# A change to a kernel

A Trainium2 kernel in raw Bass for eight cores. Each change is traced through the code before it is run; then its result is given, and at the end why.

## The inputs

From the reference program:

~~~python
kernel_name = 'mk_seq_postln_d1_jaxref_r8_890d24'
_drawn_inputs = setup_inputs
def setup_inputs(seed: int=0):
    np.random.seed(seed)
    _w = jnp.asarray
    def _L0_attn_setup():
        import jax, jax.numpy as jnp
        import numpy as np
        B, S, HID = (2, 256, 256)
        NH, D_NOPE, D_ROPE, D_Q, D_V, LORA = (16, 128, 64, 192, 128, 64)
        SCALE = D_Q ** (-0.5)
        EPS = 1e-06
        def _rms_norm(x, weight, eps=EPS):
            xf = x.astype(jnp.float32)
            var = jnp.mean(xf * xf, axis=-1, keepdims=True)
            return (weight * (xf * jax.lax.rsqrt(var + eps))).astype(x.dtype)
        def _rotate_half(x):
            half = x.shape[-1] // 2
            return jnp.concatenate([-x[..., half:], x[..., :half]], axis=-1)
        key = jax.random.key(seed)
        ks = jax.random.split(key, 5)
        return {'hidden_states': jax.random.normal(ks[0], (B, S, HID), dtype=jnp.float32), 'Wq': jax.random.normal(ks[1], (NH * D_Q, HID), dtype=jnp.float32) * 0.02, 'Wkva': jax.random.normal(ks[2], (LORA + D_ROPE, HID), dtype=jnp.float32) * 0.02, 'kv_a_norm_weight': jnp.ones((LORA,), dtype=jnp.float32), 'Wkvb': jax.random.normal(ks[3], (NH * (D_NOPE + D_V), LORA), dtype=jnp.float32) * 0.02, 'Wo': jax.random.normal(ks[4], (HID, NH * D_V), dtype=jnp.float32) * 0.02, 'cos': jnp.ones((1, D_ROPE), dtype=jnp.float32), 'sin': jnp.zeros((1, D_ROPE), dtype=jnp.float32)}
    _L0_attn_in = _L0_attn_setup()
    def _L0_ffn_setup():
        import jax, jax.numpy as jnp
        import numpy as np
        DIM_IN = 256
        DIM_HIDDEN = 1024
        key = jax.random.key(seed)
        k_x, k_g, k_u, k_d = jax.random.split(key, 4)
        s_in = 1.0 / np.sqrt(DIM_IN)
        s_hid = 1.0 / np.sqrt(DIM_HIDDEN)
        x = jax.random.normal(k_x, (4, 256, DIM_IN), dtype=jnp.float32)
        w_gate = jax.random.uniform(k_g, (DIM_HIDDEN, DIM_IN), jnp.float32, -s_in, s_in)
        w_up = jax.random.uniform(k_u, (DIM_HIDDEN, DIM_IN), jnp.float32, -s_in, s_in)
        w_down = jax.random.uniform(k_d, (DIM_IN, DIM_HIDDEN), jnp.float32, -s_hid, s_hid)
        return {'x': x, 'w_gate': w_gate, 'w_up': w_up, 'w_down': w_down}
    _L0_ffn_in = _L0_ffn_setup()
    _d = {'L0_attn_hidden_states': _L0_attn_in['hidden_states'], 'L0_attn_Wq': _L0_attn_in['Wq'], 'L0_attn_Wkva': _L0_attn_in['Wkva'], 'L0_attn_kv_a_norm_weight': _L0_attn_in['kv_a_norm_weight'], 'L0_attn_Wkvb': _L0_attn_in['Wkvb'], 'L0_attn_Wo': _L0_attn_in['Wo'], 'L0_attn_cos': _L0_attn_in['cos'], 'L0_attn_sin': _L0_attn_in['sin'], 'L0_ffn_w_gate': _L0_ffn_in['w_gate'], 'L0_ffn_w_up': _L0_ffn_in['w_up'], 'L0_ffn_w_down': _L0_ffn_in['w_down']}
    _x0 = _d['L0_attn_hidden_states']
    _d['L0_attn_hidden_states'] = jax.random.normal(jax.random.fold_in(jax.random.key(seed), 1), (8, 256, 256), dtype=_x0.dtype)
    del _x0
    return _d
def setup_inputs(seed=0):
    import zlib
    import numpy as np
    out = dict(_drawn_inputs(seed))
    spreads = {'L0_attn_kv_a_norm_weight': (1.0, 0.6),
     'L0_attn_cos': (1.0, 0.6),
     'L0_attn_sin': (0.0, 0.8)}
    factors = {'L0_attn_Wq': 8.0}
    for name, (base, spread) in spreads.items():
        noise = np.random.default_rng([zlib.crc32(name.encode()), seed]).standard_normal(out[name].shape)
        drawn = base * np.exp(spread * noise) if base else spread * noise
        out[name] = jnp.asarray(drawn.astype(out[name].dtype))
    for name, factor in factors.items():
        out[name] = (out[name] * factor).astype(out[name].dtype)
    return out
~~~

## The kernel

This version passes the check below. Parts that the changes do not touch are left out, as marked.

~~~python
from contextlib import ExitStack
import numpy as np
import concourse.bass as bass
from concourse import mybir
from concourse.alu_op_type import AluOpType as ALU
F32 = mybir.dt.float32
F32R = mybir.dt.float32r
ACT = mybir.ActivationFunctionType
N_CORES = 8
P = 128
S, HID = 256, 256
NH, NOPE, ROPE, DV, LORA = 16, 128, 64, 128, 64
DQ = NOPE + ROPE
FF = 1024
NT = S // P
NC = HID // P
NP = NH // 2
NJ = FF // P
NL = 4
ND = 2
WF = 2 * 2 * NC * P
A_SLOTS, B_SLOTS, F_SLOTS = 4, 3, 3
PROJECTED = {NP - 2: [0], NP - 1: [1, 2, 3]}
SPLIT_IN = [[], [0], [1], [2], [3], [4], [], []]
FIRST_POOL = 5
TURNED = 4
BY_TOKENS = 4
SCALE = float(DQ) ** -0.5
RMS_EPS = 1e-6
LN_EPS = 1e-5
MASKED = -3.0e38
TOP = 3.4e38
CAUSAL = 3 * P
WA_K, WA_PE, WA = 2 * HID, 2 * HID + 2 * LORA, 2 * HID + 2 * LORA + NC * 2 * ROPE
HALF = ROPE // 2
AT_SIN, AT_NORM, LINE = ROPE, 2 * ROPE, 2 * ROPE + LORA
ROW_SAME, ROW_SWAP, ROW = LORA, LORA + ROPE, LORA + 2 * ROPE
XW = NC * (S + P)
WB_O, WB = 2 * LORA, 2 * LORA + 2 * HID
def layer(nc, xw_in, x_in, line_in, wa, wb, wff, out):
    with ExitStack() as ctx:
        def sb(name, shape, dt=F32):
            return ctx.enter_context(nc.sbuf_tensor(name, shape, dt))
        def pb(name, shape):
            return ctx.enter_context(nc.psum_tensor(name, shape, F32))
        def sem(name):
            return ctx.enter_context(nc.semaphore(name))
        warm = sb("warm", [P, S], F32R)
        ident = sb("ident", [P, P])
# ... lines 50 to 62 left out
        b_hi, b_lo = (sb(f"b_{n}", [P, NP, HID], F32R) for n in ("hi", "lo"))
# ... lines 64 to 67 left out
        xt_hi, xt_lo = (sb(f"xt_{n}", [P, NC, S], F32R) for n in ("hi", "lo"))
        ckv = sb("ckv", [P, NT, P])
        squares = sb("squares", [P, NT, LORA])
        ssq, msq, rms = (sb(n, [P, NT]) for n in ("ssq", "msq", "rms"))
        kt = sb("kt", [P, P])
        kt_hi, kt_lo = (sb(f"kt_{n}", [P, S], F32R) for n in ("hi", "lo"))
        at = sb("at", [P, HID])
        q0 = sb("q0", [P, 2, 2, P])
        q1_hi, q1_lo = (sb(f"q1_{n}", [P, 2, 2, P], F32R) for n in ("hi", "lo"))
        prob = sb("prob", [P, 2, 2, CAUSAL])
        nmax, rowsum, rrow = (sb(n, [P, 2, 2, NT]) for n in ("nmax", "rowsum", "rrow"))
        pt = sb("pt", [P, 2, CAUSAL])
        o_hi, o_lo = (sb(f"o_{n}", [P, NP, S], F32R) for n in ("hi", "lo"))
        x_tok = sb("x_tok", [P, NT, HID])
        stats = sb("stats", [P, NT, 6])
        moments = sb("moments", [P, NT, 2])
        vareps, rstd = sb("vareps", [P, NT]), sb("rstd", [P, NT])
        x1, y = sb("x1", [P, NT, HID]), sb("y", [P, NT, HID])
# ... lines 86 to 91 left out
        s_ps = [pb(f"s_ps{h}", [P, 512]) for h in range(2)]
        t_ps = [pb(f"t_ps{h}", [P, 512]) for h in range(2)]
        o_ps = pb("o_ps", [P, 2, S])
        o_bank = o_ps[:, :, :].rearrange("p h s -> p (h s)")
        early_q_ps = o_ps
        a_ps = pb("a_ps", [P, 512])
        b_ps = pb("b_ps", [P, 512])
# ... lines 99 to 120 left out
        b_done, b_hi_ready, b_lo_ready = sem("b_done"), sem("b_hi_ready"), sem("b_lo_ready")
        at_done, at_ready = sem("at_done"), sem("at_ready")
        q_done, q_act_ready, q_lo_ready = sem("q_done"), sem("q_act_ready"), sem("q_lo_ready")
        s_done, max_ready, exp_ready, rrow_ready, prob_ready, t_done, pt_ready = (
            [sem(f"{n}{h}") for h in range(2)] for n in (
                "s_done", "max_ready", "exp_ready", "rrow_ready", "prob_ready", "t_done", "pt_ready"))
        o_done, o_hi_ready, o_lo_ready = (sem(n) for n in ("o_done", "o_hi_ready", "o_lo_ready"))
# ... lines 128 to 139 left out
        def a_fold(to, s):
            return to[:, :, 2 * s:2 * s + 2, 0:LORA]
        def a_rope(to, s):
            return to[:, :, 2 * s:2 * s + 2, LORA:P]
        def q_bank(s):
            return early_q_ps if s == 1 else q_ps
        def o_of_ps(s):
            return (s_ps[0] if s == NP - 2 else o_bank)[:, 0:S]
        def fold_bank(s):
            return s_ps[0] if s == 1 else a_ps
        def fold_of_ps(s):
            return fold_bank(s)[:, 0:NC * P].rearrange("p (c h l) -> p c h l", c=NC, h=2)
        def rope_of_raw(s):
            return wa_raw[:, s % A_SLOTS, WA_PE:WA].rearrange("p (c h d) -> p c h d", c=NC, h=2)
        def gu_of(parts, g, c, j):
            at = ((j % 2 * 2 + g) * NC + c) * P
            return parts[:, j // 2, at:at + P]
        def four_of(parts, g, c):
            return parts[:, 0:BY_TOKENS // 2, :].rearrange("p i (j g c f) -> p g c i j f", j=2, g=2, c=NC)[:, g, c, :, :, :]
        def unit(j):
            return j - BY_TOKENS + NT
        def chunk_of(parts, n):
            return parts[:, n // 2, n % 2 * (WF // 2):(n % 2 + 1) * (WF // 2)]
        def raw_of(n):
            return ff_raw[:, n // 2 % F_SLOTS, n % 2 * (WF // 2):(n % 2 + 1) * (WF // 2)]
        def dn_of(parts, j):
            return parts[:, NL + j // 4, j % 4 * HID:(j % 4 + 1) * HID]
        block = ctx.enter_context(nc.Block())
        @block.sync
        def _(sp):
            def load_a(s):
                if s >= A_SLOTS:
                    sp.wait_ge(a_done, s - A_SLOTS + 1)
                    sp.wait_ge(pe_lo_ready, s - A_SLOTS + 1)
                sp.dma_start(wa_raw[:, s % A_SLOTS, :], wa[s]).then_inc(wa_loaded[s], 16)
            def load_b(s):
                if s >= B_SLOTS:
                    sp.wait_ge(b_done, s - B_SLOTS + 1)
                sp.dma_start(wb_raw[:, s % B_SLOTS, :], wb[s]).then_inc(wb_loaded[s], 16)
            def load_f(i):
                if i >= F_SLOTS:
                    sp.wait_ge(gu_lo_ready, min(2 * (i - F_SLOTS + 1), FIRST_POOL))
                if i == F_SLOTS + 2:
                    sp.wait_ge(late_lo_ready, 1)
                sp.dma_start(ff_raw[:, i % F_SLOTS, :], wff[i]).then_inc(ff_loaded[i], 16)
            load_a(0)
            sp.dma_start(xw[:, :], xw_in).then_inc(xw_loaded, 16)
            for s in range(1, A_SLOTS):
                load_a(s)
            load_b(0)
            load_b(1)
            load_a(4)
            load_f(0)
            load_a(5)
            load_b(2)
            load_a(6)
            load_f(1)
            load_b(3)
            load_a(7)
            load_b(4)
            load_f(2)
# ... lines 201 to 212 left out
        def _(pe):
            def three(ps, w_hi, w_lo, m_hi, m_lo, start, stop):
                nc.tensor.matmul(ps, w_hi, m_hi, start=start, stop=False)
                nc.tensor.matmul(ps, w_hi, m_lo, start=False, stop=False)
                return nc.tensor.matmul(ps, w_lo, m_hi, start=False, stop=stop)
            def keep_busy(n, ps):
                for _ in range(n):
                    nc.tensor.matmul(ps[:, 0:S], warm[:, 0:P], warm[:, :], start=True, stop=True)
            def fold_a(s):
                pe.wait_ge(wa_loaded[s], 16)
                if s >= 2:
                    pe.wait_ge(a_lo_ready, 1 if s == 2 else s)
                for c in range(NC):
                    for h in range(2):
                        at = (c * 2 + h) * LORA
                        last = nc.tensor.matmul(fold_bank(s)[:, at:at + LORA],
                                                wa_raw[:, s % A_SLOTS, h * HID + c * P:h * HID + (c + 1) * P],
                                                wa_raw[:, s % A_SLOTS, WA_K + h * LORA:WA_K + (h + 1) * LORA],
                                                start=True, stop=True)
                last.then_inc(a_done, 1)
            def fold_turned(s):
                pe.wait_ge(wa_loaded[s], 16)
                for h in range(2):
                    last = nc.tensor.matmul(b_ps[h * LORA:(h + 1) * LORA, HID:2 * HID],
                                            wa_raw[:, s % A_SLOTS, WA_K + h * LORA:WA_K + (h + 1) * LORA],
                                            wa_raw[:, s % A_SLOTS, h * HID:(h + 1) * HID], start=True, stop=True)
                last.then_inc(at_done, 1)
            def turn_fold(s):
                pe.wait_ge(at_ready, s - TURNED + 1)
                pe.wait_ge(a_lo_ready, s)
                for c in range(NC):
                    last = nc.tensor.transpose(a_ps[:, c * P:(c + 1) * P], at[:, c * P:(c + 1) * P], ident[:, :])
                last.then_inc(a_done, 1)
            def queries(s):
                if s >= 2:
                    pe.wait_ge(q_lo_ready, 1 if s == 2 else s)
                pe.wait_ge(a_lo_ready, s + 1)
                pe.wait_ge(pe_lo_ready, s + 1)
                for h in range(2):
                    n = 2 * s + h
                    for c in range(NC):
                        if n == 0:
                            pe.wait_ge(xt_lo_ready[c], 1)
                        last = three(q_bank(s)[:, h, :], a_hi[:, c, n, :], a_lo[:, c, n, :], xt_hi[:, c, :], xt_lo[:, c, :],
                                     c == 0, c == NC - 1)
                last.then_inc(q_done, 1)
            def scores(s):
                pe.wait_ge(q_lo_ready, s + 1)
                i = s % 2
                for h in range(2):
                    if s >= 1:
                        pe.wait_ge(max_ready[h], s)
                    nc.tensor.matmul(s_ps[h][:, 0:P], q0[:, i, h, :], kt[:, :], start=True, stop=True)
                    last = three(s_ps[h][:, P:CAUSAL], q1_hi[:, i, h, :], q1_lo[:, i, h, :], kt_hi[:, :], kt_lo[:, :],
                                 True, True)
                    last.then_inc(s_done[h], 1)
            def transposes(s):
                for h in range(2):
                    if s >= 1:
                        pe.wait_ge(pt_ready[h], s)
                    pe.wait_ge(prob_ready[h], s + 1)
                    for i in range(3):
                        last = nc.tensor.transpose(t_ps[h][:, i * P:(i + 1) * P],
                                                   prob[:, s % 2, h, i * P:(i + 1) * P], ident[:, :])
                    last.then_inc(t_done[h], 1)
            def values(s):
                for h in range(2):
                    pe.wait_ge(pt_ready[h], s + 1)
                if s == NP - 2:
                    pe.wait_ge(max_ready[0], NP)
                elif s >= 1:
                    pe.wait_ge(o_lo_ready, min(s, NP - 2))
                for k in range(NT):
                    cols = slice(0, S) if k == 0 else slice(S, CAUSAL)
                    for h in range(2):
                        last = nc.tensor.matmul(o_of_ps(s)[h * LORA:(h + 1) * LORA, k * P:S], ckv[:, k, 0:LORA],
                                                pt[:, h, cols], start=(k == 0), stop=(k == NT - 1))
                last.then_inc(o_done, 1)
            def fold_b(s):
                pe.wait_ge(wb_loaded[s], 16)
                if s >= 1:
                    pe.wait_ge(b_lo_ready, s)
                for h in range(2):
                    last = nc.tensor.matmul(b_ps[h * LORA:(h + 1) * LORA, 0:HID],
                                            wb_raw[:, s % B_SLOTS, h * LORA:(h + 1) * LORA],
                                            wb_raw[:, s % B_SLOTS, WB_O + h * HID:WB_O + (h + 1) * HID],
                                            start=True, stop=True)
                last.then_inc(b_done, 1)
            def project(pairs, tiles=range(NT)):
                for s in pairs:
                    pe.wait_ge(o_lo_ready, s + 1)
                    pe.wait_ge(b_lo_ready, s + 1)
                    if s == 0:
                        pe.wait_ge(out_seeded, tiles[0] + 1)
                    for t in tiles:
                        cols = slice(t * P, (t + 1) * P)
                        last = three(out_ps[t][:, 0:HID], o_hi[:, s, cols], o_lo[:, s, cols], b_hi[:, s, :],
                                     b_lo[:, s, :], False, s == NP - 1)
                        if s == NP - 1:
                            last.then_inc(out_done, 1)
            def open_sums(ps):
                for t in range(NT):
                    last = nc.tensor.matmul(ps[t][:, 0:HID], warm[:, 0:P], warm[:, :], start=True, stop=False)
                return last
# ... lines 317 to 351 left out
            last.then_inc(kt_done, 1)
            queries(1)
            pe.wait_ge(kt_lo_ready, 1)
            scores(0)
            queries(2)
            fold_a(3)
            scores(1)
            fold_b(0)
            fold_turned(TURNED)
            for s in range(NP):
                transposes(s)
                if s + TURNED < NP:
                    turn_fold(s + TURNED)
                if s == NP - 3:
                    pe.wait_ge(q_lo_ready, NP)
                    open_sums(out_ps).then_inc(out_opened, 1)
                if s + 2 < NP:
                    scores(s + 2)
                if s + 3 < NP:
                    queries(s + 3)
                if s + 1 < NP:
                    fold_b(s + 1)
                if s + TURNED + 1 < NP:
                    fold_turned(s + TURNED + 1)
                project(PROJECTED.get(s, []), [0])
                values(s)
            project(range(4, NP), [0])
            project(range(NP - 1), [1])
            def turn(t):
                pe.wait_ge(x1_ready, t + 1)
                for c in range(NC):
                    last = nc.tensor.transpose(x1t_ps[t][:, c * P:(c + 1) * P], x1[:, t, c * P:(c + 1) * P],
                                               ident[:, :])
                last.then_inc(x1t_done, 1)
            def of_tokens(t, g):
                return slice(t * P, (t + 1) * P), tok_ps[t][g][:, 0:BY_TOKENS * P]
            def by_tokens_hi(t, g, between=None):
                if g == 0:
                    pe.wait_ge(gu_lo_ready, BY_TOKENS)
                    pe.wait_ge(x1t_hi_ready, t + 1)
                tok, ps = of_tokens(t, g)
                for c in range(NC):
                    nc.tensor.matmul(ps, x1t_hi[:, c, tok], four_of(ff_hi, g, c), start=(c == 0), stop=False)
                    if between is not None and c == NC - 1:
                        turn(between)
                    nc.tensor.matmul(ps, x1t_hi[:, c, tok], four_of(ff_lo, g, c), start=False, stop=False)
            def by_tokens_lo(t, g):
                if g == 0:
                    pe.wait_ge(x1t_lo_ready, t + 1)
                tok, ps = of_tokens(t, g)
                for c in range(NC):
                    last = nc.tensor.matmul(ps, x1t_lo[:, c, tok], four_of(ff_hi, g, c), start=False,
                                            stop=(c == NC - 1))
                if g == 1:
                    last.then_inc(gu_done, 1)
# ... lines 407 to 419 left out
            def turn_back():
                pe.wait_ge(h_ready, NT)
                for j in range(BY_TOKENS):
                    for t in range(NT):
                        at = j % 2 * S + t * P
                        last = nc.tensor.transpose(ht_ps[j // 2][:, at:at + P], h_tok[:, t, j * P:(j + 1) * P],
                                                   ident[:, :])
                    if j % 2:
                        last.then_inc(ht_done, 1)
# ... lines 429 to 448 left out
        def _(act):
            def copy(to, of):
                return nc.scalar.activation(to, of, ACT.Copy)
            def fold_hi(s):
                act.wait_ge(a_done, s + 1)
                copy(a_fold(a_hi, s), fold_of_ps(s)).then_inc(a_hi_ready, 1)
            def q_parts(s):
                act.wait_ge(q_done, s + 1)
                copy(q0[:, s % 2, :, :], q_bank(s)[:, :, 0:P])
                copy(q1_hi[:, s % 2, :, :], q_bank(s)[:, :, P:S]).then_inc(q_act_ready, 1)
            def exps(s, h):
                act.wait_ge(max_ready[h], s + 1)
                i = s % 2
                for t, cols in ((0, slice(0, P)), (1, slice(P, CAUSAL))):
                    last = nc.scalar.activation(prob[:, i, h, cols], prob[:, i, h, cols], ACT.Exp,
                                                bias=nmax[:, i, h, t:t + 1], scale=-1.0,
                                                accum_out=rowsum[:, i, h, t:t + 1])
                last.then_inc(exp_ready[h], 1)
            def pt_copy(s):
                act.wait_ge(t_done[0], s + 1)
                copy(pt[:, 0, :], t_ps[0][:, 0:CAUSAL]).then_inc(pt_ready[0], 1)
            def o_high(s):
                act.wait_ge(o_done, s + 1)
                copy(o_hi[:, s, :], o_of_ps(s)).then_inc(o_hi_ready, 1)
            def at_copy(s):
                act.wait_ge(at_done, s - TURNED + 1)
                copy(at[:, :], b_ps[:, HID:2 * HID]).then_inc(at_ready, 1)
            def b_high(s):
                act.wait_ge(b_done, s + 1)
                copy(b_hi[:, s, :], b_ps[:, 0:HID]).then_inc(b_hi_ready, 1)
            def out_seed(t):
                if t == 0:
                    act.wait_ge(x_loaded, 16)
                    act.wait_ge(out_opened, 1)
                copy(out_ps[t][:, 0:HID], x_tok[:, t, :]).then_inc(out_seeded, 1)
            def dn_seed(t):
                if t == 0:
                    act.wait_ge(dn_opened, 1)
                copy(dn_ps[t][:, 0:HID], x1[:, t, :]).then_inc(dn_seeded, 1)
            def gate_up_high(j):
                act.wait_ge(ff_loaded[j // 2], 16)
                copy(chunk_of(ff_hi, j), raw_of(j)).then_inc(gu_hi_ready, 1)
            act.dma_start(line[:, :], line_in).then_inc(line_loaded, 16)
            act.wait_ge(xw_loaded, 16)
            copy(xt_hi[:, 0, :], xt[:, 0, :]).then_inc(xt_hi_ready[0], 1)
            fold_hi(0)
            act.wait_ge(ckv_done, 1)
            for t in range(NT):
                last = nc.scalar.activation(squares[:, t, :], ckv_ps[:, t * P:t * P + LORA], ACT.Square,
# ... lines 498 to 503 left out
            fold_hi(2)
            act.wait_ge(kt_done, 1)
            copy(kt[:, :], kt_ps[:, 0:P])
            copy(kt_hi[:, :], kt_ps[:, 0:S]).then_inc(kt_hi_ready, 1)
            q_parts(1)
            for h in range(2):
                exps(0, h)
            q_parts(2)
            fold_hi(3)
            exps(1, 0)
            at_copy(TURNED)
            b_high(0)
            pt_copy(0)
            exps(1, 1)
            for s in range(NP):
                if s >= 1:
                    pt_copy(s)
                    o_high(s - 1)
                for j in SPLIT_IN[s]:
                    gate_up_high(j)
                if s == NP - 3:
                    for t in range(NT):
                        out_seed(t)
                if s + 2 < NP:
                    exps(s + 2, 0)
                if s == NP - 3:
                    b_high(s + 1)
                if s + 2 < NP:
                    exps(s + 2, 1)
                if s + 3 < NP:
                    q_parts(s + 3)
                if s + 4 < NP:
                    fold_hi(s + 4)
                if s + TURNED + 1 < NP:
                    at_copy(s + TURNED + 1)
                if s + 1 < NP and s != NP - 3:
                    b_high(s + 1)
            o_high(NP - 1)
            for t in range(NT):
                act.wait_ge(x1t_done, t + 1)
                copy(x1t_hi[:, :, t * P:(t + 1) * P], x1t_ps[t][:, 0:NC * P].rearrange("p (c s) -> p c s", c=NC))\
                    .then_inc(x1t_hi_ready, 1)
                act.wait_ge(x1_ready, t + 1)
                dn_seed(t)
            for t in range(NT):
                act.wait_ge(gu_done, t + 1)
                nc.scalar.activation(act_t[:, t, :], tok_ps[t][0][:, 0:BY_TOKENS * P], ACT.Tanh, scale=0.5)\
                    .then_inc(tanh_ready, 1)
            for j in range(BY_TOKENS, NJ + 1):
                if j < NJ:
                    act.wait_ge(gu_done, unit(j) + 1)
                    if j >= BY_TOKENS + 2:
                        act.wait_ge(h_ready, unit(j) - 1)
                    nc.scalar.activation(act_g[:, j % 2, :], gu_ps[j % len(gu_ps)][:, 0:S], ACT.Tanh, scale=0.5)\
                        .then_inc(tanh_ready, 1)
                if j - 1 >= BY_TOKENS:
                    act.wait_ge(h_ready, unit(j))
                    copy(h_hi[:, j - 1, :], h_sum[:, (j - 1) % 2, :]).then_inc(h_hi_ready, 1)
                if j == BY_TOKENS + 1:
                    for k in range(BY_TOKENS // 2):
                        act.wait_ge(ht_done, k + 1)
                        copy(h_hi[:, 2 * k:2 * k + 2, :], ht_ps[k][:, 0:2 * S]).then_inc(ht_hi_ready, 1)
        @block.vector
        def _(dve):
            tt, stt = nc.vector.tensor_tensor, nc.vector.scalar_tensor_tensor
            def low(to, of, high):
                return tt(to, of, high.bitcast(F32), ALU.subtract)
            def fold_lo(s):
                dve.wait_ge(a_hi_ready, s + 1)
                low(a_fold(a_lo, s), fold_of_ps(s), a_fold(a_hi, s)).then_inc(a_lo_ready, 1)
            def q_low(s):
                dve.wait_ge(q_act_ready, s + 1)
                low(q1_lo[:, s % 2, :, :], q_bank(s)[:, :, P:S], q1_hi[:, s % 2, :, :]).then_inc(q_lo_ready, 1)
            def maxima(s, h):
                dve.wait_ge(s_done[h], s + 1)
                if s == 0 and h == 0:
                    dve.wait_ge(mask_ready, 1)
                i = s % 2
                for t, cols in ((0, slice(0, P)), (1, slice(P, CAUSAL))):
                    last = nc.vector.tensor_tensor_reduce(
                        out=prob[:, i, h, cols], in0=s_ps[h][:, cols], in1=mask[:, (1 - t) * P:2 * P], scale=-SCALE,
                        scalar=TOP, op0=ALU.add, op1=ALU.min, accum_out=nmax[:, i, h, t:t + 1])
                last.then_inc(max_ready[h], 1)
            def row_reciprocals(s, h):
                dve.wait_ge(exp_ready[h], s + 1)
                nc.vector.reciprocal(rrow[:, s % 2, h, :], rowsum[:, s % 2, h, :]).then_inc(rrow_ready[h], 1)
            def pt_copy(s):
                dve.wait_ge(t_done[1], s + 1)
                nc.vector.tensor_copy(pt[:, 1, :], t_ps[1][:, 0:CAUSAL]).then_inc(pt_ready[1], 1)
            def o_low(s):
                dve.wait_ge(o_hi_ready, s + 1)
                low(o_lo[:, s, :], o_of_ps(s), o_hi[:, s, :]).then_inc(o_lo_ready, 1)
            def b_low(s):
                dve.wait_ge(b_hi_ready, s + 1)
                low(b_lo[:, s, :], b_ps[:, 0:HID], b_hi[:, s, :]).then_inc(b_lo_ready, 1)
            def gate_up_low(j):
                dve.wait_ge(gu_hi_ready, j + 1)
                low(chunk_of(ff_lo, j), raw_of(j), chunk_of(ff_hi, j)).then_inc(gu_lo_ready, 1)
            def moments_of(i, ps, done, t):
                dve.wait_ge(done, t + 1)
                nc.vector.bn_stats(stats[:, t, :], ps[t][:, 0:HID]).then_inc(stats_ready, 1)
                dve.wait_ge(stats_ready, i * NT + t + 1)
                nc.vector.bn_aggr(moments[:, t, :], stats[:, t, :]).then_inc(moments_ready, 1)
                dve.wait_ge(moments_ready, i * NT + t + 1)
                nc.vector.tensor_scalar(vareps[:, t:t + 1], moments[:, t, 1:2], LN_EPS, None, ALU.add)\
                    .then_inc(vareps_ready, 1)
            def scale_to(i, ps, t, to, ready):
                dve.wait_ge(rstd_ready, i * NT + t + 1)
                nc.vector.tensor_scalar(to[:, t, :], ps[t][:, 0:HID], moments[:, t, 0:1], rstd[:, t:t + 1],
                                        ALU.subtract, ALU.mult).then_inc(ready, 1)
            nc.vector.memset(warm[:, :].bitcast(F32), 0.0).then_inc(warm_ready, 1)
            nc.vector.memset(ones[:, :], 1.0)
            nc.vector.memset(row[:, :], 0.0).then_inc(row_products, 1)
            dve.wait_ge(line_loaded, 16)
            tt(cs_sq[:, :], line[:, 0:2 * ROPE], line[:, 0:2 * ROPE], ALU.mult).then_inc(row_products, 1)
# ... lines 619 to 629 left out
            dve.wait_ge(spread_done, 1)
            nc.vector.tensor_copy(spread[:, :], spread_ps[:, 0:ROW]).then_inc(spread_ready, 1)
            dve.wait_ge(xt_hi_ready[0], 1)
            low(xt_lo[:, 0, :], xt[:, 0, :], xt_hi[:, 0, :]).then_inc(xt_lo_ready[0], 1)
            fold_lo(0)
            dve.wait_ge(ssq_ready, 1)
            nc.vector.tensor_scalar(msq[:, :], ssq[:, :], 1.0 / LORA, RMS_EPS, ALU.mult, ALU.add).then_inc(msq_ready, 1)
            dve.wait_ge(ckv_ready, 1)
            dve.wait_ge(spread_ready, 1)
# ... lines 639 to 641 left out
            same = spread[:, ROW_SAME:ROW_SWAP].unsqueeze(1).broadcast_to([P, NT, ROPE])
            tt(ckv[:, :, LORA:P], k_raw[:, :, :], same, ALU.mult).then_inc(k_swapped, 1)
            dve.wait_ge(k_swapped, 1)
            tt(ckv[:, :, LORA:P], ckv[:, :, LORA:P], k_swap[:, :, :], ALU.add)
# ... lines 646 to 653 left out
            dve.wait_ge(kt_hi_ready, 1)
            low(kt_lo[:, :], kt_ps[:, 0:S], kt_hi[:, :]).then_inc(kt_lo_ready, 1)
            maxima(0, 0)
            q_low(1)
            maxima(0, 1)
            for h in range(2):
                row_reciprocals(0, h)
            q_low(2)
            fold_lo(3)
            for h in range(2):
                maxima(1, h)
            row_reciprocals(1, 0)
            pt_copy(0)
            b_low(0)
            for s in range(NP):
                if s >= 1:
                    pt_copy(s)
                if s >= NP - 3:
                    o_low(s - 1)
                if s + 2 < NP:
                    maxima(s + 2, 0)
                    if s == 0:
                        row_reciprocals(1, 1)
                    maxima(s + 2, 1)
                if 1 <= s < NP - 3:
                    o_low(s - 1)
                for j in SPLIT_IN[s]:
                    gate_up_low(j)
                if s + 2 < NP:
                    row_reciprocals(s + 2, 0)
                if s == NP - 3:
                    b_low(s + 1)
                if s + 2 < NP:
                    row_reciprocals(s + 2, 1)
                if s + 3 < NP:
                    q_low(s + 3)
                if s + 4 < NP:
                    fold_lo(s + 4)
                if s + 1 < NP and s != NP - 3:
                    b_low(s + 1)
            o_low(NP - 1)
            def x1t_low(t):
                cols = slice(t * P, (t + 1) * P)
                dve.wait_ge(x1t_hi_ready, t + 1)
                low(x1t_lo[:, :, cols], x1t_ps[t][:, 0:NC * P].rearrange("p (c s) -> p c s", c=NC), x1t_hi[:, :, cols])\
                    .then_inc(x1t_lo_ready, 1)
            moments_of(0, out_ps, out_done, 0)
# ... lines 701 to 705 left out
            def h_low(j):
                dve.wait_ge(h_hi_ready, j - BY_TOKENS + 1)
                low(h_lo[:, j, :], h_sum[:, j % 2, :], h_hi[:, j, :]).then_inc(h_lo_ready, 1)
            def ht_low(k):
                dve.wait_ge(ht_hi_ready, k + 1)
                low(h_lo[:, 2 * k:2 * k + 2, :], ht_ps[k][:, 0:2 * S], h_hi[:, 2 * k:2 * k + 2, :])\
                    .then_inc(ht_lo_ready, 1)
# ... lines 713 to 737 left out
        def _(pool):
            def keep(to, of):
                return nc.gpsimd.tensor_scalar(to, of, 1.0, 1.0, ALU.mult, ALU.mult)
            def low(to, of, high):
                return nc.gpsimd.tensor_tensor(to, of, high.bitcast(F32), ALU.subtract)
            def rope_parts(s):
                pool.wait_ge(wa_loaded[s], 16)
                keep(a_rope(a_hi, s), rope_of_raw(s)).then_inc(pe_hi_ready, 1)
                pool.wait_ge(pe_hi_ready, s + 1)
                low(a_rope(a_lo, s), rope_of_raw(s), a_rope(a_hi, s)).then_inc(pe_lo_ready, 1)
            def normalise(s, h):
                pool.wait_ge(rrow_ready[h], s + 1)
                i = s % 2
                for t, cols in ((0, slice(0, P)), (1, slice(P, CAUSAL))):
                    last = nc.gpsimd.tensor_scalar(prob[:, i, h, cols], prob[:, i, h, cols], rrow[:, i, h, t:t + 1],
                                                   1.0, ALU.mult, ALU.mult)
                last.then_inc(prob_ready[h], 1)
            def late_parts(j):
                pool.wait_ge(ff_loaded[j // 2], 16)
                keep(chunk_of(ff_hi, j), raw_of(j)).then_inc(late_hi_ready, 1)
                pool.wait_ge(late_hi_ready, j - FIRST_POOL + 1)
                low(chunk_of(ff_lo, j), raw_of(j), chunk_of(ff_hi, j)).then_inc(late_lo_ready, 1)
            def down_parts(n):
                pool.wait_ge(ff_loaded[NL + n // 2], 16)
                keep(chunk_of(ff_hi, NJ + n), raw_of(NJ + n)).then_inc(dn_hi_ready, 1)
                pool.wait_ge(dn_hi_ready, n + 1)
                low(chunk_of(ff_lo, NJ + n), raw_of(NJ + n), chunk_of(ff_hi, NJ + n)).then_inc(dn_lo_ready, 1)
            def inverse_roots(i):
                for t in range(NT):
                    pool.wait_ge(vareps_ready, i * NT + t + 1)
                    nc.gpsimd.tensor_tensor(rstd[:, t:t + 1], vareps[:, t:t + 1], mhalf[:, t:t + 1], ALU.pow)\
                        .then_inc(rstd_ready, 1)
            nc.gpsimd.memset(ident[:, :], 0.0).then_inc(zeroed, 1)
            pool.wait_ge(zeroed, 1)
            nc.gpsimd.affine_select(out=ident[:, :], in_=ident[:, :], compare_op=ALU.not_equal, fill=1.0, base=0,
# ... lines 773 to 781 left out
            pool.wait_ge(xt_hi_ready[1], 1)
            low(xt_lo[:, 1, :], xt[:, 1, :], xt_hi[:, 1, :]).then_inc(xt_lo_ready[1], 1)
            pool.wait_ge(msq_ready, 1)
            pool.wait_ge(mhalf_ready, 1)
            nc.gpsimd.tensor_tensor(rms[:, :], msq[:, :], mhalf[:, :], ALU.pow).then_inc(rms_ready, 1)
            rope_parts(1)
            rope_parts(2)
            rope_parts(3)
            for h in range(2):
                normalise(0, h)
            for s in range(NP):
                if s + 1 < NP:
                    for h in range(2):
                        normalise(s + 1, h)
                if s + 4 < NP:
                    rope_parts(s + 4)
            for j in range(FIRST_POOL, NJ - 1):
                late_parts(j)
            inverse_roots(0)
            late_parts(NJ - 1)
            for n in range(2 * ND):
                down_parts(n)
            inverse_roots(1)
def kernel(L0_attn_hidden_states, L0_attn_Wq, L0_attn_Wkva, L0_attn_kv_a_norm_weight, L0_attn_Wkvb, L0_attn_Wo,
# ... lines 806 to 808 left out
    def laid(a):
        return np.ascontiguousarray(a)
# ... lines 811 to 833 left out
    args = [nc.dram_tensor(name, a.shape, F32, kind="ExternalInput").ap() for name, a in cores[0].items()]
    out = nc.dram_tensor("out_dram", (S, HID), F32, kind="ExternalOutput").ap()
# ... lines 836 to 839 left out
~~~

## The check

Each version is built for the chip and then run in the instruction-level simulator with its race detector on. The run must end, and the outputs must be finite and agree with the reference within bounds. A version can fail by a data race, a semaphore race, a deadlock, NaN or inf, wrong values, a read of memory that it has not written, or a refusal by the build. The simulator fills memory that was never written with NaN and refuses most reads of bytes that still belong to an earlier tile.

## Change 1, to the kernel above

~~~diff
--- before.py
+++ after.py
@@ -20,8 +20,7 @@
 ND = 2
 WF = 2 * 2 * NC * P
 A_SLOTS, B_SLOTS, F_SLOTS = 4, 3, 3
-PROJECTED = {NP - 2: [0], NP - 1: [1, 2, 3]}
-SPLIT_IN = [[], [0], [1], [2], [3], [4], [], []]
+SPLIT_IN = {0: [0], 2: [1, 2], 4: [3, 4], 6: []}
 FIRST_POOL = 5
 TURNED = 4
 BY_TOKENS = 4
@@ -71,12 +70,12 @@
         ssq, msq, rms = (sb(n, [P, NT]) for n in ("ssq", "msq", "rms"))
         kt = sb("kt", [P, P])
         kt_hi, kt_lo = (sb(f"kt_{n}", [P, S], F32R) for n in ("hi", "lo"))
-        at = sb("at", [P, HID])
+        at = sb("at", [P, 2, HID])
         q0 = sb("q0", [P, 2, 2, P])
         q1_hi, q1_lo = (sb(f"q1_{n}", [P, 2, 2, P], F32R) for n in ("hi", "lo"))
         prob = sb("prob", [P, 2, 2, CAUSAL])
         nmax, rowsum, rrow = (sb(n, [P, 2, 2, NT]) for n in ("nmax", "rowsum", "rrow"))
-        pt = sb("pt", [P, 2, CAUSAL])
+        pt = sb("pt", [P, 2, 2, CAUSAL])
         o_hi, o_lo = (sb(f"o_{n}", [P, NP, S], F32R) for n in ("hi", "lo"))
         x_tok = sb("x_tok", [P, NT, HID])
         stats = sb("stats", [P, NT, 6])
@@ -143,12 +142,19 @@
             return to[:, :, 2 * s:2 * s + 2, LORA:P]
         def q_bank(s):
             return early_q_ps if s == 1 else q_ps
+        def half(s):
+            return slice(s % 2 * S, (s % 2 + 1) * S)
         def o_of_ps(s):
-            return (s_ps[0] if s == NP - 2 else o_bank)[:, 0:S]
+            return o_bank[:, half(s)]
+        def b_of_ps(s):
+            return b_ps[:, half(s + 1)]
+        def at_of_ps(s):
+            return s_ps[0][:, half(s)]
         def fold_bank(s):
             return s_ps[0] if s == 1 else a_ps
         def fold_of_ps(s):
-            return fold_bank(s)[:, 0:NC * P].rearrange("p (c h l) -> p c h l", c=NC, h=2)
+            cols = half(s) if s >= TURNED else slice(0, NC * P)
+            return fold_bank(s)[:, cols].rearrange("p (c h l) -> p c h l", c=NC, h=2)
         def rope_of_raw(s):
             return wa_raw[:, s % A_SLOTS, WA_PE:WA].rearrange("p (c h d) -> p c h d", c=NC, h=2)
         def gu_of(parts, g, c, j):
@@ -189,8 +195,8 @@
             load_b(0)
             load_b(1)
             load_a(4)
+            load_a(5)
             load_f(0)
-            load_a(5)
             load_b(2)
             load_a(6)
             load_f(1)
@@ -232,8 +238,9 @@
                 last.then_inc(a_done, 1)
             def fold_turned(s):
                 pe.wait_ge(wa_loaded[s], 16)
+                pe.wait_ge(max_ready[0], 2 if s < TURNED + 2 else 4)
                 for h in range(2):
-                    last = nc.tensor.matmul(b_ps[h * LORA:(h + 1) * LORA, HID:2 * HID],
+                    last = nc.tensor.matmul(at_of_ps(s)[h * LORA:(h + 1) * LORA, :],
                                             wa_raw[:, s % A_SLOTS, WA_K + h * LORA:WA_K + (h + 1) * LORA],
                                             wa_raw[:, s % A_SLOTS, h * HID:(h + 1) * HID], start=True, stop=True)
                 last.then_inc(at_done, 1)
@@ -241,7 +248,8 @@
                 pe.wait_ge(at_ready, s - TURNED + 1)
                 pe.wait_ge(a_lo_ready, s)
                 for c in range(NC):
-                    last = nc.tensor.transpose(a_ps[:, c * P:(c + 1) * P], at[:, c * P:(c + 1) * P], ident[:, :])
+                    last = nc.tensor.transpose(a_ps[:, half(s)][:, c * P:(c + 1) * P],
+                                               at[:, s % 2, c * P:(c + 1) * P], ident[:, :])
                 last.then_inc(a_done, 1)
             def queries(s):
                 if s >= 2:
@@ -258,6 +266,8 @@
                 last.then_inc(q_done, 1)
             def scores(s):
                 pe.wait_ge(q_lo_ready, s + 1)
+                if s in (2, 4):
+                    pe.wait_ge(at_ready, s)
                 i = s % 2
                 for h in range(2):
                     if s >= 1:
@@ -278,22 +288,20 @@
             def values(s):
                 for h in range(2):
                     pe.wait_ge(pt_ready[h], s + 1)
-                if s == NP - 2:
-                    pe.wait_ge(max_ready[0], NP)
-                elif s >= 1:
-                    pe.wait_ge(o_lo_ready, min(s, NP - 2))
+                if s >= 2:
+                    pe.wait_ge(o_lo_ready, s - s % 2)
                 for k in range(NT):
                     cols = slice(0, S) if k == 0 else slice(S, CAUSAL)
                     for h in range(2):
                         last = nc.tensor.matmul(o_of_ps(s)[h * LORA:(h + 1) * LORA, k * P:S], ckv[:, k, 0:LORA],
-                                                pt[:, h, cols], start=(k == 0), stop=(k == NT - 1))
+                                                pt[:, s % 2, h, cols], start=(k == 0), stop=(k == NT - 1))
                 last.then_inc(o_done, 1)
             def fold_b(s):
                 pe.wait_ge(wb_loaded[s], 16)
                 if s >= 1:
-                    pe.wait_ge(b_lo_ready, s)
+                    pe.wait_ge(b_lo_ready, s - (s + 1) % 2)
                 for h in range(2):
-                    last = nc.tensor.matmul(b_ps[h * LORA:(h + 1) * LORA, 0:HID],
+                    last = nc.tensor.matmul(b_of_ps(s)[h * LORA:(h + 1) * LORA, :],
                                             wb_raw[:, s % B_SLOTS, h * LORA:(h + 1) * LORA],
                                             wb_raw[:, s % B_SLOTS, WB_O + h * HID:WB_O + (h + 1) * HID],
                                             start=True, stop=True)
@@ -358,23 +366,37 @@
             scores(1)
             fold_b(0)
             fold_turned(TURNED)
-            for s in range(NP):
+            fold_turned(TURNED + 1)
+            for s in range(0, NP - 2, 2):
                 transposes(s)
-                if s + TURNED < NP:
-                    turn_fold(s + TURNED)
-                if s == NP - 3:
+                if s + 4 < NP:
+                    turn_fold(s + 4)
+                queries(s + 3)
+                scores(s + 2)
+                transposes(s + 1)
+                if s + 4 < NP:
+                    turn_fold(s + 5)
+                else:
                     pe.wait_ge(q_lo_ready, NP)
                     open_sums(out_ps).then_inc(out_opened, 1)
-                if s + 2 < NP:
-                    scores(s + 2)
-                if s + 3 < NP:
-                    queries(s + 3)
-                if s + 1 < NP:
-                    fold_b(s + 1)
-                if s + TURNED + 1 < NP:
-                    fold_turned(s + TURNED + 1)
-                project(PROJECTED.get(s, []), [0])
+                scores(s + 3)
+                if s + 4 < NP:
+                    queries(s + 4)
+                if s == 0:
+                    fold_turned(TURNED + 2)
+                    fold_turned(TURNED + 3)
+                fold_b(s + 1)
+                fold_b(s + 2)
                 values(s)
+                values(s + 1)
+            transposes(NP - 2)
+            project([0, 1], [0])
+            transposes(NP - 1)
+            project([2], [0])
+            fold_b(NP - 1)
+            values(NP - 2)
+            values(NP - 1)
+            project([3], [0])
             project(range(4, NP), [0])
             project(range(NP - 1), [1])
             def turn(t):
@@ -466,16 +488,16 @@
                 last.then_inc(exp_ready[h], 1)
             def pt_copy(s):
                 act.wait_ge(t_done[0], s + 1)
-                copy(pt[:, 0, :], t_ps[0][:, 0:CAUSAL]).then_inc(pt_ready[0], 1)
+                copy(pt[:, s % 2, 0, :], t_ps[0][:, 0:CAUSAL]).then_inc(pt_ready[0], 1)
             def o_high(s):
                 act.wait_ge(o_done, s + 1)
                 copy(o_hi[:, s, :], o_of_ps(s)).then_inc(o_hi_ready, 1)
             def at_copy(s):
-                act.wait_ge(at_done, s - TURNED + 1)
-                copy(at[:, :], b_ps[:, HID:2 * HID]).then_inc(at_ready, 1)
+                act.wait_ge(at_done, 2 if s < TURNED + 2 else 4)
+                copy(at[:, s % 2, :], at_of_ps(s)).then_inc(at_ready, 1)
             def b_high(s):
-                act.wait_ge(b_done, s + 1)
-                copy(b_hi[:, s, :], b_ps[:, 0:HID]).then_inc(b_hi_ready, 1)
+                act.wait_ge(b_done, min(s + 1 + s % 2, NP))
+                copy(b_hi[:, s, :], b_of_ps(s)).then_inc(b_hi_ready, 1)
             def out_seed(t):
                 if t == 0:
                     act.wait_ge(x_loaded, 16)
@@ -511,33 +533,46 @@
             q_parts(2)
             fold_hi(3)
             exps(1, 0)
-            at_copy(TURNED)
             b_high(0)
+            for s in (TURNED, TURNED + 1):
+                at_copy(s)
             pt_copy(0)
+            fold_hi(TURNED)
             exps(1, 1)
-            for s in range(NP):
-                if s >= 1:
+            for s in range(0, NP, 2):
+                if s >= 2:
                     pt_copy(s)
+                    if s + 4 < NP:
+                        fold_hi(s + 4)
+                    o_high(s - 2)
                     o_high(s - 1)
-                for j in SPLIT_IN[s]:
+                if s + 3 < NP:
+                    q_parts(s + 3)
+                for j in SPLIT_IN[s][:1]:
                     gate_up_high(j)
-                if s == NP - 3:
+                pt_copy(s + 1)
+                if s + 2 < NP:
+                    exps(s + 2, 0)
+                if s + 4 < NP:
+                    fold_hi(s + 5)
+                if s + 2 < NP:
+                    exps(s + 2, 1)
+                    for h in range(2):
+                        exps(s + 3, h)
+                for j in SPLIT_IN[s][1:]:
+                    gate_up_high(j)
+                if s + 4 < NP:
+                    q_parts(s + 4)
+                elif s + 2 < NP:
                     for t in range(NT):
                         out_seed(t)
+                if s == 0:
+                    for n in (TURNED + 2, TURNED + 3):
+                        at_copy(n)
+                b_high(s + 1)
                 if s + 2 < NP:
-                    exps(s + 2, 0)
-                if s == NP - 3:
-                    b_high(s + 1)
-                if s + 2 < NP:
-                    exps(s + 2, 1)
-                if s + 3 < NP:
-                    q_parts(s + 3)
-                if s + 4 < NP:
-                    fold_hi(s + 4)
-                if s + TURNED + 1 < NP:
-                    at_copy(s + TURNED + 1)
-                if s + 1 < NP and s != NP - 3:
-                    b_high(s + 1)
+                    b_high(s + 2)
+            o_high(NP - 2)
             o_high(NP - 1)
             for t in range(NT):
                 act.wait_ge(x1t_done, t + 1)
@@ -589,13 +624,13 @@
                 nc.vector.reciprocal(rrow[:, s % 2, h, :], rowsum[:, s % 2, h, :]).then_inc(rrow_ready[h], 1)
             def pt_copy(s):
                 dve.wait_ge(t_done[1], s + 1)
-                nc.vector.tensor_copy(pt[:, 1, :], t_ps[1][:, 0:CAUSAL]).then_inc(pt_ready[1], 1)
+                nc.vector.tensor_copy(pt[:, s % 2, 1, :], t_ps[1][:, 0:CAUSAL]).then_inc(pt_ready[1], 1)
             def o_low(s):
-                dve.wait_ge(o_hi_ready, s + 1)
+                dve.wait_ge(o_hi_ready, s + 2 - s % 2)
                 low(o_lo[:, s, :], o_of_ps(s), o_hi[:, s, :]).then_inc(o_lo_ready, 1)
             def b_low(s):
-                dve.wait_ge(b_hi_ready, s + 1)
-                low(b_lo[:, s, :], b_ps[:, 0:HID], b_hi[:, s, :]).then_inc(b_lo_ready, 1)
+                dve.wait_ge(b_hi_ready, min(s + 1 + s % 2, NP))
+                low(b_lo[:, s, :], b_of_ps(s), b_hi[:, s, :]).then_inc(b_lo_ready, 1)
             def gate_up_low(j):
                 dve.wait_ge(gu_hi_ready, j + 1)
                 low(chunk_of(ff_lo, j), raw_of(j), chunk_of(ff_hi, j)).then_inc(gu_lo_ready, 1)
@@ -663,34 +698,43 @@
             for h in range(2):
                 maxima(1, h)
             row_reciprocals(1, 0)
+            b_low(0)
             pt_copy(0)
-            b_low(0)
-            for s in range(NP):
-                if s >= 1:
+            fold_lo(TURNED)
+            for s in range(0, NP, 2):
+                if s >= 2:
                     pt_copy(s)
-                if s >= NP - 3:
+                    if s + 4 < NP:
+                        fold_lo(s + 4)
+                    b_low(s - 1)
+                    b_low(s)
+                    o_low(s - 2)
                     o_low(s - 1)
-                if s + 2 < NP:
-                    maxima(s + 2, 0)
-                    if s == 0:
-                        row_reciprocals(1, 1)
-                    maxima(s + 2, 1)
-                if 1 <= s < NP - 3:
-                    o_low(s - 1)
-                for j in SPLIT_IN[s]:
+                if s + 3 < NP:
+                    q_low(s + 3)
+                if s == 0:
+                    row_reciprocals(1, 1)
+                for j in SPLIT_IN[s][:1]:
                     gate_up_low(j)
                 if s + 2 < NP:
+                    for h in range(2):
+                        maxima(s + 2, h)
+                pt_copy(s + 1)
+                if s + 4 < NP:
+                    fold_lo(s + 5)
+                if s + 2 < NP:
+                    maxima(s + 3, 0)
                     row_reciprocals(s + 2, 0)
-                if s == NP - 3:
-                    b_low(s + 1)
-                if s + 2 < NP:
+                    maxima(s + 3, 1)
                     row_reciprocals(s + 2, 1)
-                if s + 3 < NP:
-                    q_low(s + 3)
+                    for h in range(2):
+                        row_reciprocals(s + 3, h)
+                for j in SPLIT_IN[s][1:]:
+                    gate_up_low(j)
                 if s + 4 < NP:
-                    fold_lo(s + 4)
-                if s + 1 < NP and s != NP - 3:
-                    b_low(s + 1)
+                    q_low(s + 4)
+            b_low(NP - 1)
+            o_low(NP - 2)
             o_low(NP - 1)
             def x1t_low(t):
                 cols = slice(t * P, (t + 1) * P)
@@ -789,12 +833,14 @@
             rope_parts(3)
             for h in range(2):
                 normalise(0, h)
-            for s in range(NP):
-                if s + 1 < NP:
+            for h in range(2):
+                normalise(1, h)
+            for s in range(0, NP - 2, 2):
+                for n in (s + 2, s + 3):
+                    if n + 2 < NP:
+                        rope_parts(n + 2)
                     for h in range(2):
-                        normalise(s + 1, h)
-                if s + 4 < NP:
-                    rope_parts(s + 4)
+                        normalise(n, h)
             for j in range(FIRST_POOL, NJ - 1):
                 late_parts(j)
             inverse_roots(0)
~~~

### Trace

1. Hunks, in diff order.
 - `SPLIT_IN` becomes a dict over even s; `PROJECTED` goes.
 - `at` and `pt` gain a slot axis.
 - `o_of_ps`, `b_of_ps` and `at_of_ps` are column halves of `o_bank`, `b_ps` and `s_ps[0]`; `fold_of_ps` uses halves of `a_ps` from s=4.
 - SP: `load_a(5)` moves before `load_f(0)`.
 - PE: new waits in `fold_turned`, `scores`, `values` and `fold_b`; the main loop goes by pairs, with its last pair unrolled.
 - ACT: `at_copy` and `b_high` wait for pairs; `o_high` keeps its wait; new order.
 - DVE: `o_low` and `b_low` wait for pairs; new order.
 - Pool: the loop of `rope_parts` and `normalise` rewritten, in the same order.

2. Dropped names. `PROJECTED` was read only by the removed `project(PROJECTED.get...)`. `SPLIT_IN[s]` is read for s=0,2,4,6, and all four keys exist. Units 0; 1,2; 3,4 come in the same order on ACT and DVE, so `gu_hi_ready >= j+1` still matches.

3. `s_ps[0]` for the turned folds. Does `fold_turned(4)` overwrite live scores? It waits `max_ready[0] >= 2`, which is maxima(1,0), the last reader. Folds 4 and 5 take columns 0:256 and 256:512. `at_copy` waits `at_done >= 2`, so ACT never reads while fold 5 is writing. `scores(2)` waits `at_ready >= 2`. For folds 6 and 7 the values are 4, 4, and `scores(4)` waits `at_ready >= 4`. The bank is closed on both rounds.

4. `at` slots. `at_copy(6)` rewrites slot 0. Its `at_done >= 4` comes from PE after turn_fold(4) and turn_fold(5), and TensorE matmuls complete in program order (the Trainium skill, the TensorE page). No overlap.

5. `a_ps` halves. `turn_fold(5)` waits `a_lo_ready >= 5`, hence fold_lo(4), which itself follows fold_hi(4). `turn_fold(6)` needs 6 and `turn_fold(7)` needs 7. One fold at a time occupies the bank, so the halves never meet.

6. `b_ps` halves. b_of_ps(0) is the upper half, 1 the lower, 2 the upper. `fold_b` waits `s - (s+1)%2`: s=1 and 2 wait 1, s=3 and 4 wait 3, s=5 and 6 wait 5, s=7 waits 7. `b_high` waits min(s+1+s%2, 8): 1, 3, 3, 5, 5, 7, 7, 8. `b_low` waits for the same numbers on `b_hi_ready`. So PE finishes a pair, then ACT reads both, then DVE reads both, then PE goes on. Bank use is strictly in turn.

7. Query slots. q_parts(3) rewrites slot 1, last read by scores(1). queries(3) is issued after scores(1), and its `q_done` covers that. queries(4) follows scores(2), queries(5) follows scores(3), queries(6) follows scores(4), queries(7) follows scores(5). Good for all trips. `o_ps` holds queries(1); scores(2) waits `q_lo_ready >= 3` before values(0), so q_low(1) is done.

8. `prob` and `pt`. maxima(3) rewrites prob slot 1 after scores(3), which PE issues after transposes(1). pt_copy(2) waits for transposes(2), issued after values(0), the last reader of pt slot 0. rowsum and rrow are reused behind the same chains.

9. Does the first trip deadlock? ACT: exps(1,0), b_high(0), at_copy(4), at_copy(5), pt_copy(0), fold_hi(4), exps(1,1). PE: fold_b(0), folds 4 and 5, transposes(0), turn_fold(4), queries(3), scores(2), transposes(1). exps(1,1) needs only maxima(1,1). transposes(1) needs row_reciprocals(1,1), then normalise(1), both without a later PE item. On Pool, rope_parts(4) needs load_a(4), which waits a_done 1. fold_turned(6) needs maxima(3,0), which follows fold_lo(5), which needs fold_hi(5) behind exps(2,0). Everything it needs is already issued.

10. Middle and last trips. At s=4: queries(7), scores(6), transposes(5), then `q_lo_ready >= 8`, supplied by q_low(7) at DVE s=4; open_sums, then out_seed on ACT. fold_b(7) waits `b_lo_ready >= 7`, given by b_low(5) and b_low(6) at DVE s=6. values(6) needs `o_lo_ready >= 6`, given by o_low(4) and o_low(5). No cycle appears. The bank aliases of `out_ps` are in lines left out and are not judged.

11. `o_bank` halves. values(0) writes columns 0:256 and values(1) 256:512 of one bank, back to back on PE. The second `start=True` clears bits, but values(0)'s group is complete by then, so the sums survive. `values(s)` waits `s - s%2`: s=2 and 3 wait 2, s=6 and 7 wait 6. The open question is the reader `o_high`, which still has `act.wait_ge(o_done, s + 1)`: o_high(0) needs only o_done 1, while values(1) may still be writing the bank. `o_low` was moved to `s + 2 - s % 2`; `o_high` was not.

12. In the loop, for s=2, ACT runs `pt_copy(s)` first, which waits `t_done[0] >= 3`. transposes(2) is issued after values(1), so by PE's completion order values(1) has landed. The same holds at s=4 (transposes(4) after values(3)) and s=6 (transposes(6) after values(5)). Six of the eight o_high calls are therefore covered by another semaphore.

13. The tail is different. PE's order is transposes(6), project, transposes(7), project, `fold_b(NP - 1)`, `values(NP - 2)`, `values(NP - 1)`. ACT at s=6 runs pt_copy(6), o_high(4), o_high(5), pt_copy(7), b_high(7), then o_high(6). pt_copy(7) shows only transposes(7) done, before values(6). b_high(7) waits `b_done >= 8`, from fold_b(7), also before values(6). o_high(6) waits `o_done >= 7`, raised at the end of values(6). Nothing on ACT waits for values(7).

14. Does values(7) wait for o_high(6)? Its waits are `pt_ready[h] >= 8` and `o_lo_ready >= 6`. The first comes from the two pt_copy(7), on ACT before o_high(6) and on DVE. The second comes from o_low(5). Neither follows o_high(6). So ACT reads `o_bank[:, 0:256]` on all partitions while PE writes `o_bank[:, 256:512]` on all partitions, in the same bank and same quadrants. The bytes are disjoint, but the Trainium skill's PSUM page says any two engines on one bank × quadrant at once collide, disjoint columns included, and that guarding must be by bank. The old kernel put pair 6 into `s_ps[0]`, which kept these two apart; that is removed.

15. DVE's part of the tail is sound: o_low(6) waits `o_hi_ready >= 8`, after o_high(7), which waits `o_done >= 8`.

16. Weighing. Waits, slots and build shapes close elsewhere. The one unclosed place is o_high(6) against values(7): no semaphore orders them in either direction, and they come together in time, since o_done 7 releases ACT just as PE reaches values(7). The forecast is a PSUM bank conflict reported as a data race; were it tolerated, the values would be right, because the bytes do not overlap.

Verdict before the run: it fails with a data race (chance of passing: 10 in 100).

### Result

The version failed with a data race.

~~~text
PsumBankConflict: PSUM bank conflict (core 0): Activation READ(o_ps) and the earlier PE WRITE(o_ps) both use PSUM bank 5, partitions 0-31, and nothing orders them: the earlier instruction is PE instruction #322 and engine Activation is only synchronized with PE instructions through #319.
Prior Instruction I-572 :  PE Matmult out=[dt.float32@o_ps_set+384:[[512, 64], [1, 128]]] in=[dt.float32@pt_set+1024:[[1536, 128], [1, 128]], dt.float32@ckv_set+128:[[256, 128], [1, 64]]] start_tensor_calc=False stop_tensor_calc=True tile_size=(128, 64) tile_position=(0, 0) 
Current Instruction I-990 : ACT Activation wait:S[o_done]>=7 out=[dt.float32r@o_hi_set+1536:[[2048, 128], [1, 256]]] in=[dt.float32@o_ps_set:[[512, 128], [1, 256]], 0, 1, 0] func=ActivationFunctionType.Copy  update:S[o_hi_ready]++1
~~~

## Trying a fix

Steps 13 and 14 found it: I-990 is `o_high(6)`, released by `S[o_done]>=7`, and I-572, writing `o_ps_set+384` with `stop_tensor_calc=True`, is the k=1, h=0 matmul of `values(7)`. `o_high` must wait for the pair, as `o_low` does.

~~~diff
--- before.py
+++ after.py
@@ -491,5 +491,5 @@
                 copy(pt[:, s % 2, 0, :], t_ps[0][:, 0:CAUSAL]).then_inc(pt_ready[0], 1)
             def o_high(s):
-                act.wait_ge(o_done, s + 1)
+                act.wait_ge(o_done, s + 2 - s % 2)
                 copy(o_hi[:, s, :], o_of_ps(s)).then_inc(o_hi_ready, 1)
             def at_copy(s):
~~~

`o_high(6)` and `o_high(7)` now both wait for `o_done` 8, so no read of `o_bank` meets `values(7)`. The counts are 2, 2, 4, 4, 6, 6, 8, 8. The new risk is a cycle, but `values(7)` needs only both copies of `pt` for pair 7 and `o_lo_ready` 6, all ahead of `o_high(6)`. The other shared banks already wait by pairs or by turns; a hidden fault in left-out aliases is the remaining doubt. Chance of passing: 88 in 100.

The patched version passed the check.

The run confirms that ordering `o_high(6)` behind `values(7)` removes the conflict and brings no deadlock in the simulator; the patched version was not run on a chip. The patch cures the fault and gives up the overlap of that copy with `values(7)`. A wait for `o_hi_ready` at 7 in `values(7)` would be another place. The forecast's "needs only" leaves out `fold_b(7)`, ahead of it on PE, with its waits for `wb_loaded[7]` and `b_lo_ready` 7.

## Why change 1 failed

Two engines must not use one PSUM bank and quadrant at once, whatever columns they touch; the Trainium skill's PSUM page gives this rule. Colliding reads mostly return wrong data there, so a chip could raise an error and return wrong values.

In the first kernel each `values(s)` from 1 to 5 waited `o_lo_ready` at s, so both readers of the previous pair were done. Pair 6 went to `s_ps[0]`, another bank, and `values(7)` waited only for the readers of pair 5.

The trace in hindsight. The forecast before the first run was right. Steps 13 and 14 decided it: ACT's earlier waits stop before `values(7)`, and nothing that PE waits for before `values(7)` follows `o_high(6)`.

Step 13 is too broad in "Nothing on ACT waits for values(7)": `o_high(7)` waits `o_done` at 8, as step 15 says. It holds for ACT's waits up to and including that of `o_high(6)` in the failing version.

Step 16 is false for a chip in "the values would be right, because the bytes do not overlap": the PSUM skill page reports collisions at disjoint columns too, and says that colliding readers mostly get wrong data.

Step 10 leaves the aliases of `out_ps` to left-out lines. The failing result settles the doubt of step 11. The pass of the patched version settles in the simulator the deadlock doubts of steps 9 and 10.

To carry over. When a change packs two producers' outputs into halves of one PSUM bank, check for each reader, the last pair included, that the other half's writer is ordered before or after it; disjoint columns do not separate two engines in one bank and quadrant.
